# Routing-list arithmetic split across Vector, Scalar and Pool, with reordering in the attention pipeline and the shared-expert matmuls

A Trainium2 kernel in raw Bass, reviewed for correctness before it was run.

## The reference

~~~python
import numpy as np
import jax
import jax.numpy as jnp
def _softmax(x, axis=-1):
    return jax.nn.softmax(x, axis=axis)
def _gelu(x):
    return jax.nn.gelu(x, approximate=True)
def _silu(x):
    return jax.nn.silu(x)
def _sigmoid(x):
    return jax.nn.sigmoid(x)
def _layernorm(x, axis=-1, eps=1e-05):
    m = jnp.mean(x, axis=axis, keepdims=True)
    v = jnp.var(x, axis=axis, keepdims=True)
    return (x - m) / jnp.sqrt(v + eps)
def _scatter_add(tgt, idx, src, axis=0):
    return tgt.at[idx].add(src)
def _segment_sum(src, seg, n):
    return jax.ops.segment_sum(src, seg, n)
kernel_name = 'mk_flamingo_gated_d1_seqx_r8_ede6bd'
def setup_inputs(seed: int=0):
    np.random.seed(seed)
    _w = jnp.asarray
    def _rec_inputs():
        import jax
        import jax.numpy as jnp
        _rk = jax.random.key(seed)
        x = -0.0002928 + 1 * jax.random.normal(jax.random.fold_in(_rk, 1), (2, 512, 128), jnp.float32)
        _lenS = 512 - jax.random.randint(jax.random.fold_in(_rk, 7), (2,), 0, max(1, 512 // 4) + 1, jnp.int32)
        _lenS2 = 77 - jax.random.randint(jax.random.fold_in(_rk, 8), (2,), 0, max(1, 77 // 4) + 1, jnp.int32)
        _ctx_1024P = jax.random.normal(jax.random.fold_in(_rk, 11), (2, 16, 128), jnp.float32)
        _ctx_1024c = jax.random.dirichlet(jax.random.fold_in(_rk, 511), 0.3 * jnp.ones((16,), jnp.float32), (2, 77))
        _ctx_1024t = jnp.einsum('bsk,bkd->bsd', _ctx_1024c, _ctx_1024P)
        _ctx_1024t = _ctx_1024t * jax.lax.rsqrt(jnp.mean(jnp.square(_ctx_1024t)) + 1e-12) * 0.953939
        ctx_1024 = -1.39393e-06 + 0.999914 * (_ctx_1024t + 0.3 * jax.random.normal(jax.random.fold_in(_rk, 611), (2, 77, 128), jnp.float32))
        fside_BxSxS2_0 = jax.random.uniform(jax.random.fold_in(_rk, 12), (2, 512, 77), jnp.float32, 0.0, 1)
        _validS = jnp.arange(512)[None, :] < _lenS[:, None]
        _validS2 = jnp.arange(77)[None, :] < _lenS2[:, None]
        _causal = jnp.tril(jnp.ones((512, 512), dtype=bool))
        mask_BxSxS2_ik1 = jnp.where(jnp.broadcast_to(_validS2[:, None, :], (2, 512, 77)), 1, 0).astype(jnp.int32)
        _g = jax.random.normal(jax.random.fold_in(_rk, 9001), (2, 1), jnp.float32)
        _g = jnp.sign(_g) * jnp.maximum(jnp.abs(_g), 1.0) + (_g == 0) * 1.0
        g_xattn = _g[0]
        g_ffn = _g[1]
        return (x, ctx_1024, fside_BxSxS2_0, mask_BxSxS2_ik1, g_xattn, g_ffn)
    x, ctx_1024, fside_BxSxS2_0, mask_BxSxS2_ik1, g_xattn, g_ffn = _rec_inputs()
    def _L0_xattn_setup():
        import jax, jax.numpy as jnp
        import numpy as np
        NUM_HEADS = 16
        HIDDEN = 128
        B, S = (2, 256)
        def _split_heads(x, H):
            b, s, d = x.shape
            return x.reshape(b, s, H, d // H).transpose(0, 2, 1, 3)
        key = jax.random.key(seed)
        ks = jax.random.split(key, 14)
        D = HIDDEN
        scale = 1.0 / np.sqrt(D)
        inp = {'query': jax.random.normal(ks[0], (B, S, D), jnp.float32), 'key_in': jax.random.normal(ks[1], (B, S, D), jnp.float32), 'value': jax.random.normal(ks[2], (B, S, D), jnp.float32), 'group_prob': jax.random.uniform(ks[3], (B, S, S), jnp.float32), 'mask': jax.random.randint(ks[4], (B, S, S), 0, 2, jnp.int32), 'wq_k': jax.random.normal(ks[5], (D, D), jnp.float32) * scale, 'wq_b': jnp.zeros((D,), jnp.float32), 'wk_k': jax.random.normal(ks[6], (D, D), jnp.float32) * scale, 'wk_b': jnp.zeros((D,), jnp.float32), 'wv_k': jax.random.normal(ks[7], (D, D), jnp.float32) * scale, 'wv_b': jnp.zeros((D,), jnp.float32), 'wo_k': jax.random.normal(ks[8], (D, D), jnp.float32) * scale, 'wo_b': jnp.zeros((D,), jnp.float32)}
        return inp
    _L0_xattn_all = _L0_xattn_setup()
    _L0_xattn_in = {k: v for k, v in _L0_xattn_all.items() if k in ('wq_k', 'wq_b', 'wk_k', 'wk_b', 'wv_k', 'wv_b', 'wo_k', 'wo_b')}
    del _L0_xattn_all
    def _L0_ffn_setup():
        import jax, jax.numpy as jnp
        import numpy as np
        B, S, D, F, E, K = (4, 256, 128, 512, 8, 2)
        FS = 128
        LN_EPS = 1e-05
        def _swiglu(x, gu_w, dn_w):
            gate, up = jnp.split(x @ gu_w, 2, axis=-1)
            gate = jnp.clip(gate, -10.0, 10.0)
            return jax.nn.silu(gate) * up @ dn_w
        key = jax.random.key(seed)
        ks = jax.random.split(key, 6)
        s = 0.02
        return {'x': jax.random.normal(ks[0], (B, S, D), jnp.float32), 'ln_gamma': jnp.ones((D,), jnp.float32), 'ln_beta': jnp.zeros((D,), jnp.float32), 'router_w': jax.random.normal(ks[1], (D, E), jnp.float32) * s, 'gate_up_w': jax.random.normal(ks[2], (E, D, 2 * F), jnp.float32) * s, 'down_w': jax.random.normal(ks[3], (E, F, D), jnp.float32) * s, 'shared_gate_up_w': jax.random.normal(ks[4], (D, 2 * FS), jnp.float32) * s, 'shared_down_w': jax.random.normal(ks[5], (FS, D), jnp.float32) * s}
    _L0_ffn_all = _L0_ffn_setup()
    _L0_ffn_in = {k: v for k, v in _L0_ffn_all.items() if k in ('ln_gamma', 'ln_beta', 'router_w', 'gate_up_w', 'down_w', 'shared_gate_up_w', 'shared_down_w')}
    del _L0_ffn_all
    return {'x': x, 'ctx_1024': ctx_1024, 'fside_BxSxS2_0': fside_BxSxS2_0, 'mask_BxSxS2_ik1': mask_BxSxS2_ik1, 'g_xattn': g_xattn, 'g_ffn': g_ffn, 'L0_xattn_wq_k': _L0_xattn_in['wq_k'], 'L0_xattn_wq_b': _L0_xattn_in['wq_b'], 'L0_xattn_wk_k': _L0_xattn_in['wk_k'], 'L0_xattn_wk_b': _L0_xattn_in['wk_b'], 'L0_xattn_wv_k': _L0_xattn_in['wv_k'], 'L0_xattn_wv_b': _L0_xattn_in['wv_b'], 'L0_xattn_wo_k': _L0_xattn_in['wo_k'], 'L0_xattn_wo_b': _L0_xattn_in['wo_b'], 'L0_ffn_ln_gamma': _L0_ffn_in['ln_gamma'], 'L0_ffn_ln_beta': _L0_ffn_in['ln_beta'], 'L0_ffn_router_w': _L0_ffn_in['router_w'], 'L0_ffn_gate_up_w': _L0_ffn_in['gate_up_w'], 'L0_ffn_down_w': _L0_ffn_in['down_w'], 'L0_ffn_shared_gate_up_w': _L0_ffn_in['shared_gate_up_w'], 'L0_ffn_shared_down_w': _L0_ffn_in['shared_down_w']}
def reference(x, ctx_1024, fside_BxSxS2_0, mask_BxSxS2_ik1, g_xattn, g_ffn, L0_xattn_wq_k, L0_xattn_wq_b, L0_xattn_wk_k, L0_xattn_wk_b, L0_xattn_wv_k, L0_xattn_wv_b, L0_xattn_wo_k, L0_xattn_wo_b, L0_ffn_ln_gamma, L0_ffn_ln_beta, L0_ffn_router_w, L0_ffn_gate_up_w, L0_ffn_down_w, L0_ffn_shared_gate_up_w, L0_ffn_shared_down_w):
    import jax
    import jax.numpy as jnp
    def _L0_xattn_ref(query, key_in, value, group_prob, mask, wq_k, wq_b, wk_k, wk_b, wv_k, wv_b, wo_k, wo_b):
        import jax, jax.numpy as jnp
        import numpy as np
        NUM_HEADS = 16
        HIDDEN = 128
        B, S = (2, 256)
        def _split_heads(x, H):
            b, s, d = x.shape
            return x.reshape(b, s, H, d // H).transpose(0, 2, 1, 3)
        H = NUM_HEADS
        dh = query.shape[-1] // H
        q = _split_heads(query @ wq_k + wq_b, H)
        k = _split_heads(key_in @ wk_k + wk_b, H)
        v = _split_heads(value @ wv_k + wv_b, H)
        logits = jnp.einsum('bhqd,bhkd->bhqk', q, k) / jnp.sqrt(jnp.asarray(dh, q.dtype))
        neg = (1.0 - mask.astype(q.dtype)) * -1000000000.0
        logits = logits + neg[:, None, :, :]
        attn = jax.nn.softmax(logits, axis=-1)
        attn = attn * group_prob[:, None, :, :]
        out = jnp.einsum('bhqk,bhkd->bhqd', attn, v)
        out = out.transpose(0, 2, 1, 3).reshape(query.shape[0], -1, H * dh)
        return out @ wo_k + wo_b
    def _L0_ffn_ref(x, ln_gamma, ln_beta, router_w, gate_up_w, down_w, shared_gate_up_w, shared_down_w):
        import jax, jax.numpy as jnp
        import numpy as np
        B, S, D, F, E, K = (4, 256, 128, 512, 8, 2)
        FS = 128
        LN_EPS = 1e-05
        def _swiglu(x, gu_w, dn_w):
            gate, up = jnp.split(x @ gu_w, 2, axis=-1)
            gate = jnp.clip(gate, -10.0, 10.0)
            return jax.nn.silu(gate) * up @ dn_w
        b, s, d = x.shape
        xf = x.reshape(-1, d)
        mu = jnp.mean(xf, axis=-1, keepdims=True)
        var = jnp.var(xf, axis=-1, keepdims=True)
        xn = (xf - mu) * jax.lax.rsqrt(var + LN_EPS) * ln_gamma + ln_beta
        logits = xn @ router_w
        probs = jax.nn.softmax(logits, axis=-1)
        topv, topi = jax.lax.top_k(probs, K)
        topv = topv / jnp.sum(topv, axis=-1, keepdims=True)
        comb = jnp.sum(jax.nn.one_hot(topi, E, dtype=xn.dtype) * topv[..., None], axis=1)
        out = jnp.zeros_like(xf)
        for e in range(E):
            out = out + comb[:, e:e + 1] * _swiglu(xn, gate_up_w[e], down_w[e])
        out = out + _swiglu(xn, shared_gate_up_w, shared_down_w)
        return out.reshape(b, s, d)
    x = x + jnp.tanh(g_xattn[0]) * _L0_xattn_ref(_layernorm(x, axis=-1), ctx_1024, ctx_1024, fside_BxSxS2_0, mask_BxSxS2_ik1, L0_xattn_wq_k, L0_xattn_wq_b, L0_xattn_wk_k, L0_xattn_wk_b, L0_xattn_wv_k, L0_xattn_wv_b, L0_xattn_wo_k, L0_xattn_wo_b)
    x = x + jnp.tanh(g_ffn[0]) * _L0_ffn_ref(_layernorm(x, axis=-1), L0_ffn_ln_gamma, L0_ffn_ln_beta, L0_ffn_router_w, L0_ffn_gate_up_w, L0_ffn_down_w, L0_ffn_shared_gate_up_w, L0_ffn_shared_down_w)
    return x
_drawn_inputs = setup_inputs
def setup_inputs(seed=0):
    import zlib
    import numpy as np
    out = dict(_drawn_inputs(seed))
    spreads = {'L0_xattn_wq_b': (0.0, 0.8),
     'L0_xattn_wk_b': (0.0, 0.8),
     'L0_xattn_wv_b': (0.0, 0.1),
     'L0_xattn_wo_b': (0.0, 0.1),
     'L0_ffn_ln_gamma': (1.0, 0.6),
     'L0_ffn_ln_beta': (0.0, 0.8)}
    factors = {'L0_ffn_router_w': 7.859,
     'L0_ffn_gate_up_w': 6.846,
     'L0_ffn_down_w': 6.869,
     'L0_ffn_shared_gate_up_w': 8.0,
     'L0_ffn_shared_down_w': 8.0}
    for name, (base, spread) in spreads.items():
        noise = np.random.default_rng([zlib.crc32(name.encode()), seed]).standard_normal(out[name].shape)
        drawn = base * np.exp(spread * noise) if base else spread * noise
        out[name] = jnp.asarray(drawn.astype(out[name].dtype))
    for name, factor in factors.items():
        out[name] = (out[name] * factor).astype(out[name].dtype)
    return out
~~~

## The kernel before

This version passed the check below.

Parts that the change does not touch are left out, as marked.

~~~python
from contextlib import ExitStack
import concourse.bass as bass
from concourse import mybir
ALU = mybir.AluOpType
ACT = mybir.ActivationFunctionType
F32 = mybir.dt.float32
F32R = mybir.dt.float32r
BF16 = mybir.dt.bfloat16
I32 = mybir.dt.int32
U32 = mybir.dt.uint32
AX_X = mybir.AxisListType.X
def gated_block(nc, x, ctx_in, group_prob, mask, g_xattn, g_ffn, wq, bq, wk, bk, wv, bv, wo, bo,
                ln_gamma, ln_beta, router_w, gate_up_w, down_w, sh_gate_up_w, sh_down_w, out):
    P = 128
    B, S, D = x.shape
    S2 = ctx_in.shape[1]
    KP = S2 + S2 % 2
    H, DH = 16, D // 16
    G = 4
    HG = H // G
    TPB = S // P
    NT = B * TPB
    TOK = B * S
    E, F = down_w.shape[0], down_w.shape[1]
    FS = sh_down_w.shape[0]
    FC = F // P
    TOPK = 2
    PAIRS = TOPK * NT
    SLOT_TILES = TOK * TOPK // P + E - 1
    JC = SLOT_TILES + SLOT_TILES % 2
    EPS = 1e-5
    NV = 2
    SP = 3 * P // G
    QU = 2 * P
    QSCALE = float(DH) ** -0.5
# ... lines 36 to 38 left out
    normed_dram = nc.dram_tensor("normed_rows", (TOK, D), F32, kind="Internal").ap()
    chosen_dram = nc.dram_tensor("chosen_rows", (TOPK * TOK + SLOT_TILES * P, D), F32, kind="Internal").ap()
    with ExitStack() as ctx:
        def sb(name, shape, dt=F32):
            return ctx.enter_context(nc.sbuf_tensor(name, shape, dt))
        attention = ExitStack()
        def at(name, shape, dt=F32):
            return attention.enter_context(nc.sbuf_tensor(name, shape, dt))
        def sem(name):
            return ctx.enter_context(nc.semaphore(name))
        quad = ctx.enter_context(nc.psum_tensor("banks0to3", [P, 4, 512], F32))
        bank = [quad[:, i, :] for i in range(4)] + \
            [ctx.enter_context(nc.psum_tensor(f"bank{i}", [P, 512], F32))[:] for i in range(4, 8)]
# ... lines 52 to 112 left out
        def early(name, shape, dt=F32):
            return start_up.enter_context(nc.sbuf_tensor(name, shape, dt))
# ... lines 115 to 130 left out
        best_i = sb("best_i", [P, NT, 8], U32)
        choice_f = sb("choice_f", [P, TOPK, NT])
        onehot = sb("onehot", [P, TOPK, NT, E])
        member = sb("member", [P, NT, E], BF16)
        gap = sb("gap", [P, NT])
        egap = sb("egap", [P, NT])
        egap1 = sb("egap1", [P, NT])
        wgt = sb("wgt", [P, TOPK, NT])
        wgt_g = sb("wgt_g", [P, TOPK, NT])
        cnt_i = sb("cnt_i", [P, E], I32)
        tiles_i = sb("tiles_i", [P, E], I32)
        tiles_f = sb("tiles_f", [P, E])
        tiles_sq = sb("tiles_sq", [P, E, E])
        tiles_incl = sb("tiles_incl", [P, E])
        tiles_excl = sb("tiles_excl", [P, E])
        start = sb("start", [P, E])
        slot_te = sb("slot_te", [P, NT, E])
        slot_sel = sb("slot_sel", [P, TOPK, NT, E])
        slot_f = sb("slot_f", [P, PAIRS])
        slot_i = sb("slot_i", [P, PAIRS], I32)
        sj_i = sb("sj_i", [P, PAIRS], I32)
        sr_i = sb("sr_i", [P, PAIRS], I32)
        sj_b = sb("sj_b", [P, PAIRS], BF16)
        sr_b = sb("sr_b", [P, PAIRS], BF16)
        hot_r = sb("hot_r", [P, PAIRS, P], BF16)
        hot_j = sb("hot_j", [P, PAIRS, JC], BF16)
        vals = sb("vals", [P, PAIRS, NV], BF16)
        hot_v = sb("hot_v", [P, PAIRS, NV, JC], BF16)
        lists = sb("lists", [P, NV, JC])
        row_li = sb("row_li", [P, JC], I32)
        unused = sb("unused", [P, JC])
        gidx = sb("gidx", [P, JC], I32)
        sidx = sb("sidx", [P, JC], I32)
        past = sb("past", [P, JC, E])
        exp_f = sb("exp_f", [P, JC])
        exp_c = sb("exp_c", [P, JC])
        exp_i = sb("exp_i", [P, JC], I32)
        sh_gate = sb("sh_gate", [P, TOK])
        sh_silu = sb("sh_silu", [P, TOK])
# ... lines 170 to 179 left out
        y_all = sb("y_all", [P, SLOT_TILES, D])
        chosen = sb("chosen", [P, TOPK, NT, D])
        sum1 = x_sb
        shared = sb("shared", [P, TOK])
        result = z2
        def columns(e):
            return slice(e * 2 * F, (e + 1) * 2 * F)
        names = """x_in0 x_in1 ctx_in k_in v_in q_in col_in bk_in bq_in gp_in mask_in0 mask_in1 small_in sh_in gate_in
            whigh_s wlow_s down_in const iota_s headsel_s ident_s identr_s
            stats_s mv_s veps_s rstd_s z_s0 z_s1 zT_ps zT_sb q_ps qhi_s qlo_s
            ctxT_ps ctxT_sb wq3_s wk3_s k_ps bkq_s kf_s khi_s klo_s ks_s0 ks_s1 kz_s v_ps vz_s v_s neg_s0 neg_s1 neg_s negz_s tanh_s bog_s xb_s
            score_s max_s shift_s exp_s prob_s pt_ps pt_sb o_ps r_ps r_sb sum_s rsum_s rwide_s
            att_s y_ps x1_s st2_s mv2_s ve2_s rs2_s ve3_s rs3_s rr_s z2_s z2_out x2_ps x2_s
            log_ps dstep gap_s egap_s member_s rank_ps cnt_ps vals_s list_ps list_s expert_s
            shg_ps shc_s shsilu_s shh_s shd_ps base_s
            xg_s0 xg_s1 xg_s2 xg_s3 xgT_ps xf_s xh_s xgT_s gu_ps clip_s silu_s hid_s hT_ps hT_s yy_ps yy_s
            scat_s shared_s chosen_s00 chosen_s01 chosen_s10 chosen_s11 sum1_s result_s out_s""".split() + [f"gu_in{e}" for e in range(E)]
        s = {n: sem(n) for n in names}
        block = ctx.enter_context(nc.Block())
        def normalised(engine, b):
            engine.wait_ge(s["rstd_s"], b + 1)
            engine.wait_ge(s["mv_s"], TPB * (b + 1))
            engine.wait_ge(s[f"x_in{b}"], 16)
            for t in range(b * TPB, (b + 1) * TPB):
                engine.tensor_scalar(z_sb[:, t, :], x_sb[:, t, :], meanvar[:, t, 0:1], rstd[:, t:t + 1],
                                     ALU.subtract, ALU.mult).then_inc(s[f"z_s{b}"], 1)
        HEAD, UNROLL = 4, 4
        ROUNDS = (SLOT_TILES - 2 - HEAD) // UNROLL
# ... lines 208 to 219 left out
        def _(sp):
# ... lines 221 to 223 left out
            sp.dma_start(wv_sb[:], wv).then_inc(s["v_in"], 16)
            sp.dma_start(bv_sb[:], bv.rearrange("(a d) -> a d", a=1).to_broadcast([S2, D])).then_inc(s["v_in"], 16)
            for dst, v, name in ((bk_sb, bk, "bk_in"), (bq_sb, bq, "bq_in")):
                for a in range(3):
# ... lines 228 to 235 left out
            sp.dma_start(gates_sb[:, 1:2], g_ffn.rearrange("(a d) -> a d", a=1).to_broadcast([P, 1]))\
                .then_inc(s["gate_in"], 16)
            sp.dma_start(bo_sb[:], bo.rearrange("(a d) -> a d", a=1).to_broadcast([P, D])).then_inc(s["gate_in"], 16)
            for b in range(B):
                sp.dma_start(gp_sb[:, b * TPB:(b + 1) * TPB, :], gp_tiles[b]).then_inc(s["gp_in"], 16)
# ... lines 241 to 267 left out
        def _(pool):
# ... lines 269 to 281 left out
            def mask_term(b):
                half = slice(b * TPB, (b + 1) * TPB)
                pool.wait_ge(s[f"mask_in{b}"], 16)
                pool.tensor_scalar(neg[:, half], mask_sb[:, half], -1.0, 1e9, ALU.add, ALU.mult).then_inc(s["neg_s"], 1)
                pool.wait_ge(s["neg_s"], b + 1)
                pool.tensor_copy(neg_hi[:, half, 0:S2], neg[:, half]).then_inc(s[f"neg_s{b}"], 1)
                pool.wait_ge(s[f"neg_s{b}"], 1)
                pool.tensor_tensor(neg_lo[:, half, 0:S2], neg[:, half], neg_hi[:, half, 0:S2].bitcast(F32),
                                   ALU.subtract).then_inc(s[f"neg_s{b}"], 1)
            mask_term(0)
            pool.wait_ge(s["klo_s"], 1)
            pool.wait_ge(s["kf_s"], G)
            pool.wait_ge(s["headsel_s"], 1)
            for g in range(G):
                pool.tensor_tensor(k_stack[:, g, 1, :, 0:S2], k_full[:, g, 1:2, :].to_broadcast([SP, HG, S2]),
                                   headsel[:].rearrange("p (i a) -> p i a", a=1).to_broadcast([SP, HG, S2]),
                                   ALU.mult).then_inc(s["ks_s1"], 1)
            pool.iota(part_col[:], [[0, PAIRS]], base=0, channel_multiplier=1).then_inc(s["iota_s"], 1)
            pool.iota(tile_row[:], [[TOK, TOPK], [P, NT]], base=TOPK * TOK, channel_multiplier=0).then_inc(s["iota_s"], 1)
            pool.iota(dump_i[:], [[P, JC]], base=2 * TOPK * TOK, channel_multiplier=1).then_inc(s["iota_s"], 1)
            pool.memset(ones[:], 1.0).then_inc(s["const"], 1)
            pool.memset(earlier[:], 1.0).then_inc(s["const"], 1)
            pool.memset(upto[:], 1.0).then_inc(s["const"], 1)
            pool.wait_ge(s["const"], 5)
            pool.affine_select(out=earlier[:], in_=earlier[:], compare_op=ALU.is_gt, fill=0.0, base=0,
# ... lines 307 to 311 left out
            def weights_low(n):
                pool.wait_ge(s["whigh_s"], 2 * (n + 1))
                pool.tensor_tensor(gu_low[:, columns(n)], gu_low[:, columns(n)].bitcast(F32),
                                   gu_high[:, columns(n)].bitcast(F32), ALU.subtract).then_inc(s["wlow_s"], 1)
            pool.wait_ge(s["gp_in"], 16 * B)
            for t in range(NT):
                u = t % 2
                pool.wait_ge(s["exp_s"], t + 1)
                if t >= 2:
                    pool.wait_ge(s["pt_ps"], HG * (t - 1))
                pool.tensor_tensor(prob[:, u], shifted[:, u], gp_sb[:, t:t + 1, :].to_broadcast([P, H, S2]),
                                   ALU.mult).then_inc(s["prob_s"], 1)
                weights_low(t)
                if t == 1:
                    pool.wait_ge(s["bog_s"], 1)
                    pool.wait_ge(s["x_in0"], 16)
                    pool.wait_ge(s["x_in1"], 16)
                    pool.tensor_tensor(xb[:], x_sb[:], bo_g[:].rearrange("p (a d) -> p a d", a=1).to_broadcast([P, NT, D]),
                                       ALU.add).then_inc(s["xb_s"], 1)
            for b in range(B):
                half = slice(b * TPB, (b + 1) * TPB)
                pool.wait_ge(s["ve2_s"], b + 1)
                pool.tensor_tensor(rr[:, half], veps2[:, half], neghalf[:, half], ALU.pow).then_inc(s["rr_s"], 1)
            pool.wait_ge(s["z2_out"], 16 * B)
            pool.wait_ge(s["list_s"], 1)
            def gather(j):
                if j >= 4:
                    pool.wait_ge(s["xgT_ps"], j - 3)
                pool.indirect_dma_start(xg[:, j % 4, :], None, normed_dram,
                                        bass.IndirectOffsetOnAxis(ap=gidx[:, j:j + 1], axis=0))\
                    .then_inc(s[f"xg_s{j % 4}"], 16)
            def scatter(j):
                pool.wait_ge(s["yy_s"], j + 1)
                if j == 0:
                    pool.wait_ge(s["list_s"], 2)
                pool.indirect_dma_start(chosen_dram, bass.IndirectOffsetOnAxis(ap=sidx[:, j:j + 1], axis=0),
                                        y_all[:, j, :], None).then_inc(s["scat_s"], 16)
            LAG = 8
            for j in range(SLOT_TILES):
# ... lines 351 to 361 left out
        def _(act):
# ... lines 363 to 392 left out
            def weights_high(n, half):
                act.wait_ge(s[f"gu_in{n}"], 16)
                part = slice((2 * n + half) * F, (2 * n + half + 1) * F)
                evac(gu_high[:, part], gu_low[:, part].bitcast(F32)).then_inc(s["whigh_s"], 1)
            def exp_tile(t):
                u = t % 2
                act.wait_ge(s["shift_s"], t + 1)
                act.activation(shifted[:, u], shifted[:, u], ACT.Exp).then_inc(s["exp_s"], 1)
            def back_tile(t):
                u = t % 2
                for i in range(HG):
                    act.wait_ge(s["pt_ps"], HG * t + i + 1)
                    if i == 0 and t >= 2:
                        act.wait_ge(s["o_ps"], t - 1)
                    evac(probT[0:S2, u, i], bank[4 + i % 2][0:S2, :].rearrange("p (g q) -> p g q", g=G))\
                        .then_inc(s["pt_sb"], 1)
                    if i == 1 and t + 2 < NT:
                        weights_high(t + 2, 0)
                        exp_tile(t + 2)
                if t + 2 < NT:
                    weights_high(t + 2, 1)
                act.wait_ge(s["r_ps"], t + 1)
                if t >= 2:
                    act.wait_ge(s["att_s"], t - 1)
                evac(rsumT[:, u], bank[6 + u][:, P:2 * P]).then_inc(s["r_sb"], 1)
            for t in range(NT + 2):
                if t == 0:
                    act.wait_ge(s["zT_ps"], 2)
                    evac(zT[:, S:2 * S], bank[4]).then_inc(s["zT_sb"], 1)
                if t < 3:
                    q_round(t + 1)
                if t >= 2:
                    back_tile(t - 2)
                elif t < NT:
                    exp_tile(t)
                    weights_high(t, 0)
                    weights_high(t, 1)
            act.wait_ge(s["col_in"], 32)
            for b in range(B):
                act.wait_ge(s["x2_ps"], b + 1)
                act.activation(x2T[:, b * S:(b + 1) * S], bank[b], ACT.Identity, bias=col_sb[:, 1:2],
                               scale=col_sb[:, 0:1]).then_inc(s["x2_s"], 1)
            act.wait_ge(s["gap_s"], 1)
            act.activation(egap[:], gap[:], ACT.Exp).then_inc(s["egap_s"], 1)
            for b in range(B):
                act.wait_ge(s["shc_s"], b + 1)
                act.activation(sh_silu[:, b * S:(b + 1) * S], sh_gate[:, b * S:(b + 1) * S], ACT.Silu)\
                    .then_inc(s["shsilu_s"], 1)
            def rows_high(j, u):
                act.wait_ge(s["xf_s"], j + 1)
                if not isinstance(j, int) or j > 1:
                    act.wait_ge(s["gu_ps"], (j - 1) * 2)
                evac(xgT_hi[:, u], xgT[:, u]).then_inc(s["xh_s"], 1)
            def silu_tile(j, u):
                act.wait_ge(s["clip_s"], j + 1)
                act.activation(silu[:, u], gate[:, u], ACT.Silu).then_inc(s["silu_s"], 1)
            def hidden_copy(j, u):
# ... lines 450 to 471 left out
        def _(pe):
# ... lines 473 to 511 left out
            queries(0)
            def scores(t):
                b = t // TPB
                if t == 0:
# ... lines 516 to 537 left out
            def attend(t):
# ... lines 539 to 551 left out
                def weigh(i):
                    pe.wait_ge(s["pt_sb"], HG * t + i + 1)
                    if i == 0 and t >= 2:
                        pe.wait_ge(s["x1_s"], t - 1)
                    for g in range(G):
                        m = pe.matmul(bank[6 + u][32 * g:32 * g + 32, 0:P],
                                      v_pad[:, b, g, i].rearrange("p a d -> p (a d)"), probT[0:S2, u, i, g, :],
                                      start=(i == 0), stop=(i == HG - 1))
                    return m
                turn(0)
                turn(1)
                for i in range(HG):
                    m = weigh(i)
                    if i == 1 and t + 3 < NT:
                        scores(t + 3)
                    if i + 2 < HG:
                        turn(i + 2)
                m.then_inc(s["o_ps"], 1)
                pe.wait_ge(s["rwide_s"], t + 1)
                pe.transpose(bank[6 + u][:, P:2 * P], rsum_wide[:, u].rearrange("p h d -> p (h d)"), ident[:])\
                    .then_inc(s["r_ps"], 1)
            def project(t):
                pe.wait_ge(s["att_s"], t + 1)
                if t == 0:
                    pe.wait_ge(s["small_in"], 32)
                pe.matmul(bank[6 + t % 2][:, 2 * P:2 * P + D], attT[:, t % 2], wo_sb[:], start=True, stop=True).then_inc(s["y_ps"], 1)
            for n in range(3):
                scores(n)
                if n == 0:
                    rows_transposed(1)
# ... lines 582 to 587 left out
            def logits(b):
# ... lines 589 to 593 left out
                for t in range(b * TPB, (b + 1) * TPB):
                    m = pe.matmul(bank[2][:, t * E:(t + 1) * E], x2T[:, t * P:(t + 1) * P], router_sb[:],
                                  start=True, stop=True)
                m.then_inc(s["log_ps"], 1)
            def shared_up(b):
                if b == 0:
                    pe.wait_ge(s["sh_in"], 32)
# ... lines 601 to 604 left out
            logits(1)
            pe.wait_ge(s["member_s"], 1)
            for t in range(NT):
                m = pe.matmul(bank[6][:, 0:E], ones[:], member[:, t, :], start=(t == 0), stop=(t == NT - 1))
            m.then_inc(s["cnt_ps"], 1)
            rank = bank[3][:, 0:NT * E]
            for t in range(NT - 1):
                n = NT - 1 - t
                pe.matmul(bank[3][:, (t + 1) * E:NT * E], ones[:], member[:, t:t + 1, :].to_broadcast([P, n, E]),
                          start=(t == 0), stop=False, skip_group_check=True)
            m = pe.matmul(rank, earlier[:], member[:].rearrange("p t e -> p (t e)"), start=False, stop=True,
                          skip_group_check=True)
            m.then_inc(s["rank_ps"], 1)
            shared_up(0)
            shared_up(1)
            pe.wait_ge(s["vals_s"], 1)
            for n in range(PAIRS):
                m = pe.matmul(bank[7][:, 0:NV * JC], hot_r[:, n, :], hot_v[:, n].rearrange("p v j -> p (v j)"),
                              start=(n == 0), stop=(n == PAIRS - 1))
            m.then_inc(s["list_ps"], 1)
            def shared_down(b):
                pe.wait_ge(s["shh_s"], b + 1)
                pe.wait_ge(s["shc_s"], B)
                if b > 0:
                    pe.wait_ge(s["shared_s"], b)
                for t in range(TPB):
                    m = pe.matmul(bank[1][:, t * D:(t + 1) * D], sh_hT[:, (b * TPB + t) * P:(b * TPB + t + 1) * P],
                                  shdown_sb[:], start=True, stop=True)
                m.then_inc(s["shd_ps"], 1)
            def rows_tile(j, nth, r):
                pe.wait_ge(s[f"xg_s{r}"], nth * 16)
                if not isinstance(j, int) or j > 0:
                    pe.wait_ge(s["xf_s"], j)
                pe.transpose(bank[0][:, 0:P], xg[:, r], ident[:]).then_inc(s["xgT_ps"], 1)
            def products(out, high, low, first, n):
                pe.matmul(out, high, gu_high[:, bass.ds(first, n)], start=True, stop=False)
                pe.matmul(out, high, gu_low[:, bass.ds(first, n)], start=False, stop=False)
                return pe.matmul(out, low, gu_high[:, bass.ds(first, n)], start=False, stop=True)
            def gate_up_tile(j, u):
                e = pe.value_load(exp_i[0:1, bass.ds(j, 1)], min_val=0, max_val=E - 1)
# ... lines 645 to 665 left out
            pe.wait_ge(s["down_in"], 16 * E)
            pe.wait_ge(s["expert_s"], 1)
            def pe_step(j, r, n):
                if exists(j, 2):
# ... lines 670 to 674 left out
                if exists(j, -2):
                    if isinstance(j, int) and j == 2:
                        pe.wait_ge(s["list_s"], 1)
                    down_tile(j - 2, r % 2)
                if exists(j, -1):
# ... lines 680 to 682 left out
        def _(dve):
            steps = [0]
            def step(ins):
                steps[0] += 1
                ins.then_inc(s["dstep"], 1)
                dve.wait_ge(s["dstep"], steps[0])
            def layer_stats(b):
                dve.wait_ge(s[f"x_in{b}"], 16)
# ... lines 691 to 697 left out
                half = slice(b * TPB, (b + 1) * TPB)
                dve.tensor_scalar(veps[:, half], meanvar[:, half, 1], EPS, None, ALU.add).then_inc(s["veps_s"], 1)
            dve.memset(v_pad[:], 0.0).then_inc(s["vz_s"], 1)
            dve.memset(k_stack[:, :, :, :, S2:KP].bitcast(F32), 0.0).then_inc(s["kz_s"], 1)
# ... lines 702 to 705 left out
            dve.wait_ge(s["bk_in"], 48)
            dve.tensor_scalar(bkq[:], bk_sb[:], QSCALE, None, ALU.mult).then_inc(s["bkq_s"], 1)
            layer_stats(1)
            dve.wait_ge(s["iota_s"], 2)
            step(dve.tensor_scalar(part_b[:], part_i[:], 3, HG - 1, ALU.logical_shift_right, ALU.bitwise_and))
            dve.tensor_tensor(headsel[:], part_b[:], iota_i[0:SP, 0:HG], ALU.is_equal).then_inc(s["headsel_s"], 1)
            dve.wait_ge(s["bq_in"], 48)
            dve.wait_ge(s["kf_s"], G)
            low = slice(2 * P // G, SP)
            dve.tensor_copy(k_hi[low], k_full[low]).then_inc(s["khi_s"], 1)
            dve.wait_ge(s["khi_s"], 1)
            dve.tensor_tensor(k_full[low], k_full[low], k_hi[low].bitcast(F32), ALU.subtract).then_inc(s["klo_s"], 1)
            dve.wait_ge(s["klo_s"], 1)
            dve.wait_ge(s["headsel_s"], 1)
            for g in range(G):
                dve.tensor_tensor(k_stack[:, g, 0, :, 0:S2], k_full[:, g, 0:1, :].to_broadcast([SP, HG, S2]),
                                  headsel[:].rearrange("p (i a) -> p i a", a=1).to_broadcast([SP, HG, S2]),
                                  ALU.mult).then_inc(s["ks_s0"], 1)
            def q_low(n):
                mid = slice(P // G, 2 * P // G)
                for g in range(G):
                    dve.wait_ge(s["qhi_s"], n * G + g + 1)
                    q_mid = q_stack[mid, g, n * QU:(n + 1) * QU]
                    dve.scalar_tensor_tensor(out=q_mid, in0=bank[4 + g][mid, 0:QU],
                                             scalar=bq_sb[mid, g:g + 1], in1=q_mid.bitcast(F32), op0=ALU.add,
                                             op1=ALU.subtract).then_inc(s["qlo_s"], 1)
            def values_padded():
                dve.wait_ge(s["v_ps"], 1)
# ... lines 734 to 745 left out
            def soft_sum(t):
                u = t % 2
                dve.wait_ge(s["exp_s"], t + 1)
                dve.tensor_reduce(sums[:, u, :], shifted[:, u], AX_X, ALU.add).then_inc(s["sum_s"], 1)
            def soft_recip(t):
                u = t % 2
                dve.wait_ge(s["sum_s"], t + 1)
                dve.reciprocal(rsum[:, u, :], sums[:, u, :]).then_inc(s["rsum_s"], 1)
            def soft_wide(t):
# ... lines 755 to 758 left out
                dve.tensor_copy(rsum_wide[:, u], rsum[:, u, :].rearrange("p (h a) -> p h a", a=1)
                                .to_broadcast([P, H, DH])).then_inc(s["rwide_s"], 1)
            def normalise(t):
                u = t % 2
                dve.wait_ge(s["r_sb"], t + 1)
                if t >= 2:
                    dve.wait_ge(s["y_ps"], t - 1)
                dve.tensor_tensor(attT[:, u], bank[6 + u][:, 0:P], rsumT[:, u], ALU.mult).then_inc(s["att_s"], 1)
            def residual(t):
                dve.wait_ge(s["y_ps"], t + 1)
                if t == 0:
                    dve.wait_ge(s["xb_s"], 1)
                dve.scalar_tensor_tensor(out=x1[:, t, :], in0=bank[6 + t % 2][:, 2 * P:2 * P + D], scalar=tanh_g[:, 0:1], in1=xb[:, t, :],
                                         op0=ALU.mult, op1=ALU.add).then_inc(s["x1_s"], 1)
            def stats_2(t):
                dve.wait_ge(s["x1_s"], t + 1)
# ... lines 775 to 786 left out
            def normalised_2(b):
                dve.wait_ge(s["rr_s"], b + 1)
                for t in range(b * TPB, (b + 1) * TPB):
                    dve.tensor_scalar(z2[:, t, :], x1[:, t, :], meanvar2[:, t, 0:1], rr[:, t:t + 1],
                                      ALU.subtract, ALU.mult).then_inc(s["z2_s"], 1)
            for t in range(NT + 4):
                u = t % 2
# ... lines 794 to 801 left out
                if t < NT:
# ... lines 803 to 808 left out
                    dve.tensor_tensor(by_group(shifted[:, u]), score_view,
                                      by_group(top[:, u, :].rearrange("p (h a) -> p h a", a=1).to_broadcast([P, H, S2])),
                                      ALU.subtract).then_inc(s["shift_s"], 1)
                if t < 2:
                    q_low(t + 1)
                if t == 0:
                    dve.wait_ge(s["tanh_s"], 1)
                    dve.wait_ge(s["gate_in"], 48)
                    dve.tensor_scalar(bo_g[:], bo_sb[:], tanh_g[:, 0:1], None, ALU.mult).then_inc(s["bog_s"], 1)
                if 3 <= t < NT + 3:
                    normalise(t - 3)
                if 1 <= t < NT + 1:
                    soft_sum(t - 1)
                if t >= 5:
                    stats_2(t - 5)
                if 1 <= t < NT + 1:
                    soft_recip(t - 1)
                if 1 <= t < NT + 1:
                    soft_wide(t - 1)
                if t == NT:
                    dve.wait_ge(s["iota_s"], 5)
                    dve.tensor_copy(iota_f[:], iota_i[:])
                    dve.tensor_copy(iota_b[:], iota_i[:])
                    dve.tensor_copy(vals[:, :, 0], part_col[:])
                    dve.tensor_copy(vals[:, :, 1], tile_row[:])
                    step(dve.tensor_copy(dump_f[:], dump_i[:]))
                if t == NT + 1:
                    variance_2(0)
                if t == NT + 2:
                    normalised_2(0)
            stats_2(NT - 1)
            variance_2(1)
            normalised_2(1)
            dve.wait_ge(s["log_ps"], B)
            step(dve.tensor_copy(logit[:], bank[2][:, 0:NT * E].rearrange("p (t e) -> p t e", t=NT)))
            for t in range(NT):
                m = dve.max(best[:, t, :], logit[:, t, :])
            step(m)
            for t in range(NT):
                m = dve.max_index(best_i[:, t, :], best[:, t, :], logit[:, t, :])
            dve.tensor_tensor(gap[:], best[:, :, 1], best[:, :, 0], ALU.subtract).then_inc(s["gap_s"], 1)
            step(m)
            step(dve.tensor_copy(choice_f[:], best_i[:, :, 0:TOPK].rearrange("p t k -> p k t")))
            for k in range(TOPK):
                m = dve.tensor_tensor(onehot[:, k], iota_f[:, 0:E].rearrange("p (a e) -> p a e", a=1)
                                      .to_broadcast([P, NT, E]),
                                      choice_f[:, k, :].rearrange("p (t a) -> p t a", a=1).to_broadcast([P, NT, E]),
                                      ALU.is_equal)
            step(m)
            dve.tensor_tensor(member[:], onehot[:, 0], onehot[:, 1], ALU.add).then_inc(s["member_s"], 1)
            def shared_clip(b):
                dve.wait_ge(s["shg_ps"], b + 1)
                dve.tensor_scalar(sh_gate[:, b * S:(b + 1) * S], bank[b], -10.0, 10.0, ALU.max, ALU.min)\
                    .then_inc(s["shc_s"], 1)
            dve.wait_ge(s["cnt_ps"], 1)
            step(dve.tensor_scalar(cnt_i[:], bank[6][:, 0:E], float(P - 1), None, ALU.add))
            step(dve.tensor_scalar(tiles_i[:], cnt_i[:], 7, None, ALU.logical_shift_right))
            step(dve.tensor_copy(tiles_f[:], tiles_i[:]))
            dve.wait_ge(s["const"], 7)
            step(dve.tensor_tensor(tiles_sq[:], upto[:], tiles_f[:].rearrange("p (a e) -> p a e", a=1)
                                   .to_broadcast([P, E, E]), ALU.mult))
            step(dve.tensor_reduce(tiles_incl[:], tiles_sq[:], AX_X, ALU.add))
            step(dve.tensor_tensor(tiles_excl[:], tiles_incl[:], tiles_f[:], ALU.subtract))
            step(dve.tensor_scalar(start[:], tiles_excl[:], float(P), None, ALU.mult))
            dve.wait_ge(s["rank_ps"], 1)
            step(dve.tensor_tensor(slot_te[:], bank[3][:, 0:NT * E].rearrange("p (t e) -> p t e", t=NT),
                                   start[:].rearrange("p (a e) -> p a e", a=1).to_broadcast([P, NT, E]), ALU.add))
            for k in range(TOPK):
                m = dve.tensor_tensor(slot_sel[:, k], onehot[:, k], slot_te[:], ALU.mult)
            step(m)
            step(dve.tensor_reduce(slot_f[:], slot_sel[:].rearrange("p k t e -> p (k t) e"), AX_X, ALU.add))
            step(dve.tensor_copy(slot_i[:], slot_f[:]))
            dve.tensor_scalar(sj_i[:], slot_i[:], 7, None, ALU.logical_shift_right)
            step(dve.tensor_scalar(sr_i[:], slot_i[:], P - 1, None, ALU.bitwise_and))
            dve.tensor_copy(sj_b[:], sj_i[:])
            step(dve.tensor_copy(sr_b[:], sr_i[:]))
            dve.tensor_tensor(hot_j[:], iota_b[:, 0:JC].rearrange("p (a j) -> p a j", a=1).to_broadcast([P, PAIRS, JC]),
                              sj_b[:].rearrange("p (n a) -> p n a", a=1).to_broadcast([P, PAIRS, JC]), ALU.is_equal)
            step(dve.tensor_tensor(hot_r[:], iota_b[:].rearrange("p (a r) -> p a r", a=1).to_broadcast([P, PAIRS, P]),
                                   sr_b[:].rearrange("p (n a) -> p n a", a=1).to_broadcast([P, PAIRS, P]), ALU.is_equal))
            dve.tensor_tensor(hot_v[:], hot_j[:].rearrange("p n (a j) -> p n a j", a=1).to_broadcast([P, PAIRS, NV, JC]),
                              vals[:].rearrange("p n (v a) -> p n v a", a=1).to_broadcast([P, PAIRS, NV, JC]), ALU.mult)\
                .then_inc(s["vals_s"], 1)
            shared_clip(0)
            dve.wait_ge(s["list_ps"], 1)
            step(dve.tensor_copy(lists[:], bank[7][:, 0:NV * JC].rearrange("p (v j) -> p v j", v=NV)))
            step(dve.tensor_tensor(row_li[:], lists[:, 0, :], lists[:, 1, :], ALU.add))
            dve.tensor_scalar(gidx[:], row_li[:], TOK - 1, None, ALU.bitwise_and).then_inc(s["list_s"], 1)
            step(dve.scalar_tensor_tensor(out=unused[:], in0=lists[:, 1, :], scalar=0.0, in1=dump_f[:],
                                          op0=ALU.is_equal, op1=ALU.mult))
            dve.scalar_tensor_tensor(out=sidx[:], in0=row_li[:], scalar=-float(TOPK * TOK), in1=unused[:],
                                     op0=ALU.add, op1=ALU.add).then_inc(s["list_s"], 1)
            shared_clip(1)
            step(dve.tensor_tensor(past[:], tiles_incl[:].rearrange("p (a e) -> p a e", a=1).to_broadcast([P, JC, E]),
                                   iota_f[:, 0:JC].rearrange("p (j a) -> p j a", a=1).to_broadcast([P, JC, E]),
                                   ALU.is_le))
            step(dve.tensor_reduce(exp_f[:], past[:], AX_X, ALU.add))
            step(dve.tensor_scalar(exp_c[:], exp_f[:], float(E - 1), None, ALU.min))
            dve.tensor_copy(exp_i[:], exp_c[:]).then_inc(s["expert_s"], 1)
            for b in range(B):
                c = slice(b * S, (b + 1) * S)
                dve.wait_ge(s["shsilu_s"], b + 1)
                dve.tensor_tensor(sh_hT[:, c], bank[4 + b], sh_silu[:, c], ALU.mult).then_inc(s["shh_s"], 1)
            def rows_full(j, u):
                dve.wait_ge(s["xgT_ps"], j + 1)
# ... lines 914 to 923 left out
            def hid_tile(j, u):
                dve.wait_ge(s["silu_s"], j + 1)
                dve.wait_ge(s["gu_ps"], j * 2 + 2)
                dve.tensor_tensor(hid[:, u], bank[4 + u], silu[:, u], ALU.mult).then_inc(s["hid_s"], 1)
            def dve_step(j, r, n):
                if exists(j, 0):
# ... lines 930 to 936 left out
                if isinstance(j, int) and j == 3:
                    dve.wait_ge(s["egap_s"], 1)
                    step(dve.tensor_scalar(egap1[:], egap[:], 1.0, None, ALU.add))
                    step(dve.reciprocal(wgt[:, 0, :], egap1[:]))
# ... lines 941 to 945 left out
            for b in range(B):
                dve.wait_ge(s[f"chosen_s{b}0"], 16)
                for t in range(b * TPB, (b + 1) * TPB):
                    dve.scalar_tensor_tensor(out=sum1[:, t, :], in0=chosen[:, 0, t, :], scalar=wgt_g[:, 0, t:t + 1],
                                             in1=base[:, t, :], op0=ALU.mult, op1=ALU.add).then_inc(s["sum1_s"], 1)
                dve.wait_ge(s[f"chosen_s{b}1"], 16)
                for t in range(b * TPB, (b + 1) * TPB):
                    dve.wait_ge(s["sum1_s"], t + 1)
                    dve.scalar_tensor_tensor(out=result[:, t, :], in0=chosen[:, 1, t, :], scalar=wgt_g[:, 1, t:t + 1],
                                             in1=sum1[:, t, :], op0=ALU.mult, op1=ALU.add).then_inc(s["result_s"], 1)
_INS = ['x', 'ctx_1024', 'fside_BxSxS2_0', 'mask_BxSxS2_ik1', 'g_xattn', 'g_ffn', 'L0_xattn_wq_k', 'L0_xattn_wq_b',
        'L0_xattn_wk_k', 'L0_xattn_wk_b', 'L0_xattn_wv_k', 'L0_xattn_wv_b', 'L0_xattn_wo_k', 'L0_xattn_wo_b',
        'L0_ffn_ln_gamma', 'L0_ffn_ln_beta', 'L0_ffn_router_w', 'L0_ffn_gate_up_w', 'L0_ffn_down_w',
        'L0_ffn_shared_gate_up_w', 'L0_ffn_shared_down_w']
def kernel(**inputs):
# ... lines 961 to 966 left out
    for name in _INS:
        a = _np.ascontiguousarray(inputs[name])
        arrays[f"in_{name}_dram"] = a
        args.append(nc.dram_tensor(f"in_{name}_dram", a.shape, _mybir.dt.from_np(a.dtype), kind="ExternalInput").ap())
    shape = inputs["x"].shape
    args.append(nc.dram_tensor("out_0_dram", shape, _mybir.dt.float32, kind="ExternalOutput").ap())
# ... lines 973 to 976 left out
~~~

## The change

The change shortens the serial Vector chain that turns expert ranks into slot lists. Because each expert's first slot is a multiple of 128, tile and row come separately from the rank and the expert's first tile, and the two chains are interleaved so that most of the waits are hidden behind the other chain's instruction. The two halves of `hot_v` go to ScalarE (scaled by the partition index) and Pool (multiplied by the tile row). `scores(t + 3)`, `exp_tile(t + 2)` and `shared_up(1)` move later, so that work on the critical path is issued first.

~~~diff
--- before.py
+++ after.py
@@ -142,20 +142,22 @@
         tiles_f = sb("tiles_f", [P, E])
         tiles_sq = sb("tiles_sq", [P, E, E])
         tiles_incl = sb("tiles_incl", [P, E])
         tiles_excl = sb("tiles_excl", [P, E])
-        start = sb("start", [P, E])
-        slot_te = sb("slot_te", [P, NT, E])
-        slot_sel = sb("slot_sel", [P, TOPK, NT, E])
-        slot_f = sb("slot_f", [P, PAIRS])
-        slot_i = sb("slot_i", [P, PAIRS], I32)
-        sj_i = sb("sj_i", [P, PAIRS], I32)
-        sr_i = sb("sr_i", [P, PAIRS], I32)
+        rank_te = sb("rank_te", [P, PAIRS, E])
+        rank_f = sb("rank_f", [P, PAIRS])
+        rank_i = sb("rank_i", [P, PAIRS], I32)
+        first_te = sb("first_te", [P, PAIRS, E])
+        first_f = sb("first_f", [P, PAIRS])
+        nth_i = sb("nth_i", [P, PAIRS], I32)
+        nth_f = sb("nth_f", [P, PAIRS])
+        row_i = sb("row_i", [P, PAIRS], I32)
         sj_b = sb("sj_b", [P, PAIRS], BF16)
         sr_b = sb("sr_b", [P, PAIRS], BF16)
         hot_r = sb("hot_r", [P, PAIRS, P], BF16)
         hot_j = sb("hot_j", [P, PAIRS, JC], BF16)
-        vals = sb("vals", [P, PAIRS, NV], BF16)
+        part_f = sb("part_f", [P, 1])
+        tile_row_b = sb("tile_row_b", [P, PAIRS], BF16)
         hot_v = sb("hot_v", [P, PAIRS, NV, JC], BF16)
         lists = sb("lists", [P, NV, JC])
         row_li = sb("row_li", [P, JC], I32)
         unused = sb("unused", [P, JC])
@@ -189,9 +191,9 @@
             stats_s mv_s veps_s rstd_s z_s0 z_s1 zT_ps zT_sb q_ps qhi_s qlo_s
             ctxT_ps ctxT_sb wq3_s wk3_s k_ps bkq_s kf_s khi_s klo_s ks_s0 ks_s1 kz_s v_ps vz_s v_s neg_s0 neg_s1 neg_s negz_s tanh_s bog_s xb_s
             score_s max_s shift_s exp_s prob_s pt_ps pt_sb o_ps r_ps r_sb sum_s rsum_s rwide_s
             att_s y_ps x1_s st2_s mv2_s ve2_s rs2_s ve3_s rs3_s rr_s z2_s z2_out x2_ps x2_s
-            log_ps dstep gap_s egap_s member_s rank_ps cnt_ps vals_s list_ps list_s expert_s
+            log_ps dstep gap_s egap_s partf_s member_s rank_ps cnt_ps hotj_s hotr_s hotv_s0 hotv_s1 list_ps list_s expert_s
             shg_ps shc_s shsilu_s shh_s shd_ps base_s
             xg_s0 xg_s1 xg_s2 xg_s3 xgT_ps xf_s xh_s xgT_s gu_ps clip_s silu_s hid_s hT_ps hT_s yy_ps yy_s
             scat_s shared_s chosen_s00 chosen_s01 chosen_s10 chosen_s11 sum1_s result_s out_s""".split() + [f"gu_in{e}" for e in range(E)]
         s = {n: sem(n) for n in names}
@@ -331,8 +333,12 @@
             for b in range(B):
                 half = slice(b * TPB, (b + 1) * TPB)
                 pool.wait_ge(s["ve2_s"], b + 1)
                 pool.tensor_tensor(rr[:, half], veps2[:, half], neghalf[:, half], ALU.pow).then_inc(s["rr_s"], 1)
+            pool.wait_ge(s["partf_s"], 1)
+            pool.wait_ge(s["hotj_s"], 1)
+            pool.tensor_tensor(hot_v[:, :, 1, :], hot_j[:], tile_row_b[:].rearrange("p (n a) -> p n a", a=1)
+                               .to_broadcast([P, PAIRS, JC]), ALU.mult).then_inc(s["hotv_s1"], 1)
             pool.wait_ge(s["z2_out"], 16 * B)
             pool.wait_ge(s["list_s"], 1)
             def gather(j):
                 if j >= 4:
@@ -407,10 +413,10 @@
                     evac(probT[0:S2, u, i], bank[4 + i % 2][0:S2, :].rearrange("p (g q) -> p g q", g=G))\
                         .then_inc(s["pt_sb"], 1)
                     if i == 1 and t + 2 < NT:
                         weights_high(t + 2, 0)
-                        exp_tile(t + 2)
                 if t + 2 < NT:
+                    exp_tile(t + 2)
                     weights_high(t + 2, 1)
                 act.wait_ge(s["r_ps"], t + 1)
                 if t >= 2:
                     act.wait_ge(s["att_s"], t - 1)
@@ -433,8 +439,11 @@
                 act.activation(x2T[:, b * S:(b + 1) * S], bank[b], ACT.Identity, bias=col_sb[:, 1:2],
                                scale=col_sb[:, 0:1]).then_inc(s["x2_s"], 1)
             act.wait_ge(s["gap_s"], 1)
             act.activation(egap[:], gap[:], ACT.Exp).then_inc(s["egap_s"], 1)
+            act.wait_ge(s["partf_s"], 1)
+            act.wait_ge(s["hotj_s"], 1)
+            act.activation(hot_v[:, :, 0, :], hot_j[:], ACT.Copy, scale=part_f[:]).then_inc(s["hotv_s0"], 1)
             for b in range(B):
                 act.wait_ge(s["shc_s"], b + 1)
                 act.activation(sh_silu[:, b * S:(b + 1) * S], sh_gate[:, b * S:(b + 1) * S], ACT.Silu)\
                     .then_inc(s["shsilu_s"], 1)
@@ -560,11 +569,11 @@
                     return m
                 turn(0)
                 turn(1)
                 for i in range(HG):
+                    if i + 2 == HG and t + 3 < NT:
+                        scores(t + 3)
                     m = weigh(i)
-                    if i == 1 and t + 3 < NT:
-                        scores(t + 3)
                     if i + 2 < HG:
                         turn(i + 2)
                 m.then_inc(s["o_ps"], 1)
                 pe.wait_ge(s["rwide_s"], t + 1)
@@ -615,14 +624,16 @@
             m = pe.matmul(rank, earlier[:], member[:].rearrange("p t e -> p (t e)"), start=False, stop=True,
                           skip_group_check=True)
             m.then_inc(s["rank_ps"], 1)
             shared_up(0)
-            shared_up(1)
-            pe.wait_ge(s["vals_s"], 1)
+            pe.wait_ge(s["hotr_s"], 1)
+            pe.wait_ge(s["hotv_s0"], 1)
+            pe.wait_ge(s["hotv_s1"], 1)
             for n in range(PAIRS):
                 m = pe.matmul(bank[7][:, 0:NV * JC], hot_r[:, n, :], hot_v[:, n].rearrange("p v j -> p (v j)"),
                               start=(n == 0), stop=(n == PAIRS - 1))
             m.then_inc(s["list_ps"], 1)
+            shared_up(1)
             def shared_down(b):
                 pe.wait_ge(s["shh_s"], b + 1)
                 pe.wait_ge(s["shc_s"], B)
                 if b > 0:
@@ -828,11 +839,11 @@
                 if t == NT:
                     dve.wait_ge(s["iota_s"], 5)
                     dve.tensor_copy(iota_f[:], iota_i[:])
                     dve.tensor_copy(iota_b[:], iota_i[:])
-                    dve.tensor_copy(vals[:, :, 0], part_col[:])
-                    dve.tensor_copy(vals[:, :, 1], tile_row[:])
-                    step(dve.tensor_copy(dump_f[:], dump_i[:]))
+                    dve.tensor_copy(part_f[:], part_col[:, 0:1])
+                    dve.tensor_copy(tile_row_b[:], tile_row[:])
+                    dve.tensor_copy(dump_f[:], dump_i[:]).then_inc(s["partf_s"], 1)
                 if t == NT + 1:
                     variance_2(0)
                 if t == NT + 2:
                     normalised_2(0)
@@ -859,37 +870,58 @@
             def shared_clip(b):
                 dve.wait_ge(s["shg_ps"], b + 1)
                 dve.tensor_scalar(sh_gate[:, b * S:(b + 1) * S], bank[b], -10.0, 10.0, ALU.max, ALU.min)\
                     .then_inc(s["shc_s"], 1)
+            def mark(ins):
+                steps[0] += 1
+                ins.then_inc(s["dstep"], 1)
+                return steps[0]
+            def after(count):
+                dve.wait_ge(s["dstep"], count)
+            by_pair = onehot[:].rearrange("p k t e -> p (k t) e")
             dve.wait_ge(s["cnt_ps"], 1)
-            step(dve.tensor_scalar(cnt_i[:], bank[6][:, 0:E], float(P - 1), None, ALU.add))
-            step(dve.tensor_scalar(tiles_i[:], cnt_i[:], 7, None, ALU.logical_shift_right))
-            step(dve.tensor_copy(tiles_f[:], tiles_i[:]))
+            counted = mark(dve.tensor_scalar(cnt_i[:], bank[6][:, 0:E], float(P - 1), None, ALU.add))
+            dve.wait_ge(s["rank_ps"], 1)
+            ranked = mark(dve.tensor_tensor(
+                rank_te[:].rearrange("p (k t) e -> p k (t e)", k=TOPK), onehot[:].rearrange("p k t e -> p k (t e)"),
+                bank[3][:, 0:NT * E].rearrange("p (a n) -> p a n", a=1).to_broadcast([P, TOPK, NT * E]), ALU.mult))
+            after(counted)
+            tiled = mark(dve.tensor_scalar(tiles_i[:], cnt_i[:], 7, None, ALU.logical_shift_right))
+            after(ranked)
+            ranked = mark(dve.tensor_reduce(rank_f[:], rank_te[:], AX_X, ALU.add))
+            after(tiled)
+            tiled = mark(dve.tensor_copy(tiles_f[:], tiles_i[:]))
+            after(ranked)
+            ranked = mark(dve.tensor_copy(rank_i[:], rank_f[:]))
+            after(tiled)
             dve.wait_ge(s["const"], 7)
-            step(dve.tensor_tensor(tiles_sq[:], upto[:], tiles_f[:].rearrange("p (a e) -> p a e", a=1)
-                                   .to_broadcast([P, E, E]), ALU.mult))
-            step(dve.tensor_reduce(tiles_incl[:], tiles_sq[:], AX_X, ALU.add))
-            step(dve.tensor_tensor(tiles_excl[:], tiles_incl[:], tiles_f[:], ALU.subtract))
-            step(dve.tensor_scalar(start[:], tiles_excl[:], float(P), None, ALU.mult))
-            dve.wait_ge(s["rank_ps"], 1)
-            step(dve.tensor_tensor(slot_te[:], bank[3][:, 0:NT * E].rearrange("p (t e) -> p t e", t=NT),
-                                   start[:].rearrange("p (a e) -> p a e", a=1).to_broadcast([P, NT, E]), ALU.add))
-            for k in range(TOPK):
-                m = dve.tensor_tensor(slot_sel[:, k], onehot[:, k], slot_te[:], ALU.mult)
-            step(m)
-            step(dve.tensor_reduce(slot_f[:], slot_sel[:].rearrange("p k t e -> p (k t) e"), AX_X, ALU.add))
-            step(dve.tensor_copy(slot_i[:], slot_f[:]))
-            dve.tensor_scalar(sj_i[:], slot_i[:], 7, None, ALU.logical_shift_right)
-            step(dve.tensor_scalar(sr_i[:], slot_i[:], P - 1, None, ALU.bitwise_and))
-            dve.tensor_copy(sj_b[:], sj_i[:])
-            step(dve.tensor_copy(sr_b[:], sr_i[:]))
+            tiled = mark(dve.tensor_tensor(tiles_sq[:], upto[:], tiles_f[:].rearrange("p (a e) -> p a e", a=1)
+                                           .to_broadcast([P, E, E]), ALU.mult))
+            after(ranked)
+            nth = mark(dve.tensor_scalar(nth_i[:], rank_i[:], 7, None, ALU.logical_shift_right))
+            after(tiled)
+            tiled = mark(dve.tensor_reduce(tiles_incl[:], tiles_sq[:], AX_X, ALU.add))
+            after(nth)
+            nth = mark(dve.tensor_copy(nth_f[:], nth_i[:]))
+            after(tiled)
+            tiled = mark(dve.tensor_tensor(tiles_excl[:], tiles_incl[:], tiles_f[:], ALU.subtract))
+            in_tile = mark(dve.tensor_scalar(row_i[:], rank_i[:], P - 1, None, ALU.bitwise_and))
+            after(tiled)
+            first = mark(dve.tensor_tensor(first_te[:], by_pair, tiles_excl[:].rearrange("p (a e) -> p a e", a=1)
+                                           .to_broadcast([P, PAIRS, E]), ALU.mult))
+            after(in_tile)
+            in_tile = mark(dve.tensor_copy(sr_b[:], row_i[:]))
+            after(first)
+            first = mark(dve.tensor_reduce(first_f[:], first_te[:], AX_X, ALU.add))
+            after(first)
+            tile_of = mark(dve.tensor_tensor(sj_b[:], first_f[:], nth_f[:], ALU.add))
+            after(tile_of)
             dve.tensor_tensor(hot_j[:], iota_b[:, 0:JC].rearrange("p (a j) -> p a j", a=1).to_broadcast([P, PAIRS, JC]),
-                              sj_b[:].rearrange("p (n a) -> p n a", a=1).to_broadcast([P, PAIRS, JC]), ALU.is_equal)
-            step(dve.tensor_tensor(hot_r[:], iota_b[:].rearrange("p (a r) -> p a r", a=1).to_broadcast([P, PAIRS, P]),
-                                   sr_b[:].rearrange("p (n a) -> p n a", a=1).to_broadcast([P, PAIRS, P]), ALU.is_equal))
-            dve.tensor_tensor(hot_v[:], hot_j[:].rearrange("p n (a j) -> p n a j", a=1).to_broadcast([P, PAIRS, NV, JC]),
-                              vals[:].rearrange("p n (v a) -> p n v a", a=1).to_broadcast([P, PAIRS, NV, JC]), ALU.mult)\
-                .then_inc(s["vals_s"], 1)
+                              sj_b[:].rearrange("p (n a) -> p n a", a=1).to_broadcast([P, PAIRS, JC]), ALU.is_equal)\
+                .then_inc(s["hotj_s"], 1)
+            dve.tensor_tensor(hot_r[:], iota_b[:].rearrange("p (a r) -> p a r", a=1).to_broadcast([P, PAIRS, P]),
+                              sr_b[:].rearrange("p (n a) -> p n a", a=1).to_broadcast([P, PAIRS, P]), ALU.is_equal)\
+                .then_inc(s["hotr_s"], 1)
             shared_clip(0)
             dve.wait_ge(s["list_ps"], 1)
             step(dve.tensor_copy(lists[:], bank[7][:, 0:NV * JC].rearrange("p (v j) -> p v j", v=NV)))
             step(dve.tensor_tensor(row_li[:], lists[:, 0, :], lists[:, 1, :], ALU.add))
~~~

## The check

The check is the build for the chip, then a run in the instruction-level simulator with its race detector on. The run must end, and the outputs must be finite and agree with the reference within bounds. The ways it can end:

A. it passes
B. a data race: two accesses to the same memory (SBUF, PSUM or DRAM) that nothing orders, a PSUM bank conflict among them
C. a semaphore race: a wait that different increments can meet, or an increment or clear that is not ordered with a wait and can change what the wait sees
D. deadlock or hang: instructions wait on each other for ever, whether the build finds the cycle, the simulator stops, or the run times out
E. NaN or inf turns up in an output or on the way
F. wrong values: finite, but they differ from the reference by more than the check allows
G. a read of memory that was never written or still holds another tile's data, or an access out of bounds
H. the build refuses the kernel: no space, an operand or instruction that the hardware rules do not allow, or a check of the builder such as low-precision accumulation
I. the chip stops the program with an error

## The review, before the run

**Interleaved Vector chain (most rewritten).** `mark` numbers each increment of `dstep`, and `after(n)` waits for the n-th. Only Vector increments it, in order, so each wait has one meaning.
- `cnt_i` → `after(counted)` → `tiles_i` → `after(tiled)` → `tiles_f` → `after(tiled)` → `tiles_sq` → `tiles_incl` → `tiles_excl`: each read follows a wait on its producer.
- `rank_te` → `rank_f` → `rank_i` → `nth_i`: covered by the successive `after(ranked)`. `row_i` reads `rank_i` after that same wait.
- `nth_f` and `sr_b` were issued before `first_f`, so the second `after(first)` covers both.
- `sj_b` is covered by `after(tile_of)` before `hot_j`.
- Later `step` calls use the same counter, so their numbers agree.

**Removed `step` on `dump_f`.** Vector's own reads of `iota_f`, `iota_b` and `dump_f` come after many later `dstep` waits. `part_f` and `tile_row_b` precede `dump_f`, which carries `partf_s`. The old code also relied on waiting only for the last of several Vector instructions, as in the `dve.max` loop.

**Values.** The old slot was `128*tiles_excl + rank`. Its shift by 7 is `tiles_excl + (rank >> 7)`, and its low bits are `rank & 127`, so the split is exact. `sj_b` is at most 22 and `sr_b` at most 127. Tile rows run from 2048 to 3968 in multiples of 128, at most 31·128. All are exact in bf16. The pair order `(k t)` agrees in `rank_te`, `by_pair`, `tile_row_b` and `hot_r`.

**Shapes.** `rank_te` is viewed as [128, 2, 64]. `onehot` merges to the same shape, and the PSUM operand is broadcast to it. Only one input is in PSUM.

**`hot_v`.** ScalarE writes `hot_v[:, :, 0, :]` and Pool writes `hot_v[:, :, 1, :]`. Both wait for `hotj_s`, and PE waits for `hotr_s`, `hotv_s0` and `hotv_s1`. Within one partition the writes alternate in runs of 24 bf16 elements. The bytes are disjoint, so only a detector working on bounding ranges would object. `ACT.Copy` with a [P,1] scale is an ordinary pointer operand.

**Deadlock around routing.** ScalarE reaches `hotj_s` after `gap_s`. Pool reaches it after both `rr_s` increments and long after its `const` and `iota_s` work. After `member_s`, Vector's path to `hot_j` needs only `cnt_ps`, `rank_ps` and `const` from other engines. PE finishes `shared_up(0)` before the list, so `shared_clip(0)` can run. `shared_clip(1)` comes after `list_ps`, just as `shared_up(1)` follows the list matmuls. No cycle.

**Attention reorder.** With `HG = 4`, `i + 2 == HG` fires once, at i = 2. PE now runs weigh 0, turn 2, weigh 1, turn 3, scores, weigh 2, weigh 3. Only `turn(3)` changes places with `scores(t + 3)`. ScalarE's four copies need turns 0 to 3, none of which now waits behind the scores. `exp_tile(t + 2)` needs the shift of tile t+2, whose scores were issued in `attend(t - 1)` or, for t = 0, in the opening `scores(n)` loop. Pool's `prob` and Vector's `soft_sum` for t+2 still wait on `exp_s`. `rwide_s` for tile t needs exp of t but not of t+2. No wait runs backwards.

**PSUM.** The list uses bank 7 after `hotr_s`, which follows Vector's last attention read of it. `shared_clip` shows gate b in bank b, and the `sh_hT` product shows up b in bank 4+b. Moving `shared_up(1)` therefore cannot meet the bank 7 read, and `shared_down` still waits for `shc_s` to reach B before reusing bank 1.

**Capacity.** About 1,120 bytes per partition are removed and 1,450 added. Four semaphores are added net, to roughly 140 in all. Tiles placed over closed attention space may shift, but Vector's earliest writes to the shifted ones follow all the scores.

**Least trust.** The interleaved two-engine write of `hot_v`, then the shifted SBUF placement.

A 87%, B 5%, C 1%, D 2%, E 0.5%, F 1.5%, G 0.5%, H 2%, I 0.5%

Forecast: A.

## The result

The version passed the check.

## Which parts matter

Each of these was run through the same check:

- the change without its part at lines 335 to 413 (from `pool.wait_ge(s["z2_out"], 16 * B)`) of the kernel before: deadlocked ("DeadlockException: Deadlock detected! / simulate(): machine quiescent with 56 timeline(s) still parked — deadlock: /   core 0 I-1382: parked on DeviceAcquire { device: Engine { engine: PE, component: WAIT_STAGE }, role: OTHER, parts: DeviceParts { mask: 65535, mode: 0 } }")

## Why

**The missing signal.** In the version as changed, Pool writes half of `hot_v` and ends with `.then_inc(s["hotv_s1"], 1)`. PE waits with `pe.wait_ge(s["hotv_s1"], 1)` after `shared_up(0)` and before the list matmuls.

The run without lines 335 to 413 drops that Pool write together with the later place of `exp_tile(t + 2)`, and it deadlocked. No other printed line increments `hotv_s1`, so PE stops before the list. `list_ps` then never rises, and Vector stops at `dve.wait_ge(s["list_ps"], 1)`. Without Vector, `list_s` never rises, and Pool stops at `pool.wait_ge(s["list_s"], 1)`. The printed line names only one of 56 parked timelines, and that one is for PE's wait stage.

**Place of the two `hot_v` writes.** Both stand before any wait that depends on the list.
- Pool's write comes before `pool.wait_ge(s["list_s"], 1)`. Placed after it, Pool would wait for the list while PE waited for Pool (not run).
- ScalarE's write comes before the loop with `act.wait_ge(s["shc_s"], b + 1)`. The second trip of that loop needs `shared_clip(1)`, which Vector issues after its wait on `list_ps`. With the write after the loop, ScalarE would wait for Vector, Vector for PE, and PE for `hotv_s0` (not run).

**Sharing one tensor.** ScalarE writes index 0 and Pool index 1 of the `NV` axis, in alternating runs of 24 bf16 elements. The bytes are disjoint, and the race detector raised nothing. Both engines read `hot_j` after `hotj_s`. PE reads `hot_v` after both signals and `hot_r` after `hotr_s`.

**The interleaved chain.** Only Vector increments `dstep`, and `mark` returns the count that each increment reaches. Each consumer is preceded by a wait at least as late as its producer's count. For example, `nth_f` is marked before `first_f`, so the last `after(first)` covers both inputs of `sj_b`. Had `nth_f` been issued after `first_f`, that wait would not have covered it (not run).

**Numbers.** An expert's first slot is `128 * tiles_excl`. So `(first + rank) >> 7` equals `tiles_excl + (rank >> 7)`, and the low seven bits are those of the rank alone. `SLOT_TILES` is 16 + 7 = 23, so `sj_b` is at most 22. Partition indices reach 127. Tile rows are multiples of 128 up to 2048 + 1024 + 896 = 3968, which is 31 * 128. All are exact in bf16. First slots not aligned to 128 would need a carry that this split drops.

**Attention order.** With `HG = 4`, the new test holds only at i = 2. PE issues weigh 0, turn 2, weigh 1, turn 3, `scores(t + 3)`, weigh 2, weigh 3. Compared with before, only `turn(3)` and the scores change places. `exp_tile(t + 2)` needs scores issued in `attend(t - 1)` or, for t = 0, in the opening `scores(n)` loop, and the passing run shows that moving it later in the trip closes no cycle.

**Shared-expert order.** `shared_up(1)` now follows the list matmuls, and `shared_clip(1)` already stood after Vector's `list_ps` wait. `shared_down` still waits for `shc_s` to reach `B` before it uses bank 1 again.

**What stays open.** The run with the part left out removes two edits together. That the Pool write alone decides it rests on reading the code. The chain, the `scores` move and the `shared_up(1)` move were not left out one by one; for them the evidence is the passing run and the printed code.

## On a chip

`partf_s` is attached to the copy into `dump_f`, and it stands for the completion of the earlier Vector copies into `part_f` and `tile_row_b` as well. The Trainium skill's VectorE page reports stale data when one Vector instruction reads what the one just before it wrote with no semaphore; it does not measure this form, in which another engine reads after a later instruction's signal. That this is safe on a chip rests on Vector finishing in order, and nothing shown is a chip run of this kernel.

## The review in hindsight

The forecast was right. The step that the deadlocked run bears on was following all three PE waits back to their sources: "Both wait for `hotj_s`, and PE waits for `hotr_s`, `hotv_s0` and `hotv_s1`", then checking that the paths of ScalarE, Pool and Vector to those signals need nothing from the list. The deadlocked run, whose left-out part holds the only increment of `hotv_s1`, fits that reading.

The arithmetic also holds: the split of the slot into tile and row, the bf16 ranges, and the single firing of the `scores` test at i = 2.

One small gap is in the bank 7 paragraph. It names only Vector's last attention read, while ScalarE also reads that bank in `evac(rsumT[:, u], bank[6 + u][:, P:2 * P])`. That read is ordered as well: `r_sb` comes before Vector's `normalise`, and ScalarE's own `hotv_s0` follows it in program order. The conclusion stands.

## What to carry to other kernels

When one producer is split over several engines, give each part its own semaphore, make the consumer wait for all of them, and confirm that each has an increment: the run whose left-out part held one of these increments deadlocked. Then check that each new producer stands in its engine's program before any wait that depends on the consumer's result. When two dependent chains are interleaved on one in-order counter, write down the count at each producer and check that every reader waits at least that far, since the Trainium skill's VectorE page reports stale reads between consecutive Vector instructions with no semaphore.
